# A change to a kernel

A Trainium2 kernel in raw Bass for eight cores. Each change is traced through the code before it is run; then its result is given, and at the end why.

## The inputs

From the reference program:

~~~python
kernel_name = 'mk_adj_resnorm_d1_adj_r2_6a1ece'
_drawn_inputs = setup_inputs
def setup_inputs(seed: int=0):
    np.random.seed(seed)
    _w = jnp.asarray
    def _rec_inputs():
        import jax
        import jax.numpy as jnp
        _gk = jax.random.key(seed)
        x = -9.806e-05 + 1 * jax.random.normal(jax.random.fold_in(_gk, 1), (8192, 128), jnp.float32)
        _a = jax.random.bernoulli(jax.random.fold_in(_gk, 2), 0.00195312, (8192, 8192))
        _a = jnp.logical_or(_a, jnp.eye(8192, dtype=bool))
        _af = _a.astype(jnp.float32)
        adj = _af
        return (x, adj)
    x, adj = _rec_inputs()
    def _L0_gnn_setup():
        import jax, jax.numpy as jnp
        import numpy as np
        N, F_IN, HEADS, F_OUT = (2048, 128, 4, 32)
        DENSITY = 0.05
        key = jax.random.key(seed)
        k_x, k_adj, k_w, k_as, k_ad, k_b = jax.random.split(key, 6)
        x = jax.random.normal(k_x, (N, F_IN), dtype=jnp.float32)
        adj = (jax.random.uniform(k_adj, (N, N)) < DENSITY).astype(jnp.float32)
        adj = jnp.maximum(adj, jnp.eye(N, dtype=jnp.float32))
        weight = jax.random.normal(k_w, (HEADS * F_OUT, F_IN), dtype=jnp.float32) * 0.1
        att_src = jax.random.normal(k_as, (1, HEADS, F_OUT), dtype=jnp.float32) * 0.1
        att_dst = jax.random.normal(k_ad, (1, HEADS, F_OUT), dtype=jnp.float32) * 0.1
        bias = jax.random.normal(k_b, (HEADS * F_OUT,), dtype=jnp.float32) * 0.1
        return {'x': x, 'adj_matrix': adj, 'weight': weight, 'att_src': att_src, 'att_dst': att_dst, 'bias': bias}
    _L0_gnn_all = _L0_gnn_setup()
    _L0_gnn_in = {k: v for k, v in _L0_gnn_all.items() if k in ('weight', 'att_src', 'att_dst', 'bias')}
    del _L0_gnn_all
    return {'x': x, 'adj': adj, 'L0_gnn_weight': _L0_gnn_in['weight'], 'L0_gnn_att_src': _L0_gnn_in['att_src'], 'L0_gnn_att_dst': _L0_gnn_in['att_dst'], 'L0_gnn_bias': _L0_gnn_in['bias']}
def setup_inputs(seed=0):
    import zlib
    import numpy as np
    out = dict(_drawn_inputs(seed))
    spreads = {}
    factors = {}
    for name, (base, spread) in spreads.items():
        noise = np.random.default_rng([zlib.crc32(name.encode()), seed]).standard_normal(out[name].shape)
        drawn = base * np.exp(spread * noise) if base else spread * noise
        out[name] = jnp.asarray(drawn.astype(out[name].dtype))
    for name, factor in factors.items():
        out[name] = (out[name] * factor).astype(out[name].dtype)
    return out
~~~

## The kernel

This version passes the check below.

~~~python
import numpy as np
import concourse.bass as bass
from concourse import mybir
from contextlib import ExitStack
F32 = mybir.dt.float32
F16 = mybir.dt.float16
F8 = mybir.dt.float8e4
I32 = mybir.dt.int32
ALU = mybir.AluOpType
ACT = mybir.ActivationFunctionType
AX = mybir.AxisListType
CORES = 8
P = 128
UT = 2
def gat_residual_layernorm(nc, xT, x_own, adj, weights, att_cols, bias, out):
    FEAT, N = xT.shape
    OWN = x_own.shape[0]
    HEADS = 4
    PASSES = 2
    HP = HEADS // PASSES
    FO = FEAT // HEADS
    TILES = N // P
    BLKS = OWN // P
    UNITS = TILES // UT
    TOTAL = PASSES * UNITS
    VW = FO + 1
    PW = 2 * VW
    HALF = HP * PW
    RW = HP * VW
    SETS = HP + 1
    ROW = HEADS * VW
    BANK = 512
    MAXIMA = HEADS + 2
    HBANK = 4
    HBANKS = 4
    NMASK = 9
    EDGE = [1, 3]
    CH = 4
    CHUNKS = TILES // CH
    PART_TILES = [4, 4] + [8] * (TILES // 8 - 1) + [8] * (TILES // 8) * (PASSES - 1)
    PARTS = len(PART_TILES)
    PART_START = [sum(PART_TILES[:n]) for n in range(PARTS + 1)]
    PART_UNIT = [t // UT for t in PART_START]
    PART_OF = [max(n for n in range(PARTS) if PART_UNIT[n] <= k) for k in range(PASSES * (TILES // UT))]
    WIDE = max(PART_TILES)
    FIRST = PART_TILES[0]
    QC = FIRST * HP
    QU = UT * HP
    NF = 2
    NV = 3
    CAST_FROM = 10
    XLOADS = [512, 512, 1024, 1024, 1024, 1024, 1024, 1024, 512, 512]
    X_AHEAD = 3
    S_EARLY = 14
    DCOLS = ROW + HEADS
    SIGN_SHIFT = 3
    FLAG = 2.0 ** -5
    TOP = 2.0 ** 15
    EPS = 1e-5
    PAIRS = [(j, h) for h in range(HP) for j in range(UT)]
    DBC_AFTER = [1, 2]
    PIECE = BANK
    NEGATED_EARLY = 2
    EARLY_COMPARES = ((4, 0, 0), (5, 0, 1), (6, 1, 0), (7, 1, 1), (8, 2, 0), (9, 2, 1), (10, 3, 0), (11, 3, 1))
    EARLY_SIGNS = ((9, 0), (13, 0), (17, 1), (21, 1), (25, 2), (29, 2))
    FIRST_PACK = 13
    EARLY_UNITS = 4
    LEAD = 2
    ADJ_FIRST = 2
    X_BEFORE_ADJ = 6
    RES_BEHIND = 4
    ADJ_HALF = UNITS // 2
    WEIGHTS_AT = 10
    BIAS_AT = 26
    SUMS_AT = 1
    EARLY_SIGNED = 3
    FIRST_ENDS = 8
    ENDS_AT = 4
    WARM = 28
    WA_WARM = 8
    KEEP_WARM = 12
    GROUPS = [(0, 2), (2, 3), (5, 3)]
    SCALAR_NORMS = 2
    def vector_pairs(k):
        if k < UNITS:
            return PAIRS[:1] if k > 4 and k % 2 else PAIRS[:2]
        if k < UNITS + 5 or k >= TOTAL - 3:
            return PAIRS[:2]
        return PAIRS[:1] if k < UNITS + 14 or k % 2 else PAIRS[:2]
    def scalar_pairs(k):
        return [p for p in PAIRS if p not in vector_pairs(k)]
    ctx = ExitStack()
    with ctx:
        def sb(name, shape, dt):
            return ctx.enter_context(nc.sbuf_tensor(name, shape, dt))
        def sem(name):
            return ctx.enter_context(nc.semaphore(name))
        x_all = sb("x_all", [P, N], F32)
        adj_low = sb("adj_low", [P, ADJ_HALF, UT, OWN], F8)
        adj_high = x_all[:, :].bitcast(F8).rearrange("p (u j m) -> p u j m", u=UNITS - ADJ_HALF, j=UT)
        def adj_unit(u):
            return adj_low[:, u, :, :] if u < ADJ_HALF else adj_high[:, u - ADJ_HALF, :, :]
        mask8 = sb("mask8", [P, NMASK, HP, UT, OWN], F8)
        mask_words = (mask8[:, :, :, :, :].rearrange("p q h j m -> p (q h j m)").bitcast(I32)
                      .rearrange("p (q h w) -> p q h w", q=NMASK, h=HP))
        d_bc = sb("d_bc", [P, HEADS, OWN], F32)
        hp = sb("hp", [P, PASSES, TILES * RW], F32)
        hq = hp[:, :, :].rearrange("p s (q v) -> p (s q) v", v=VW)
        raw = hp[:, 0, 0:BLKS * SETS * 2 * PW].rearrange("p (b k c) -> p b k c", b=BLKS, k=SETS)
        fbuf = sb("fbuf", [P, NF, WIDE * HP, 2, VW], F32)
        vals = sb("vals", [P, NV, 2, WIDE, HALF], F16)
        x_res = sb("x_res", [P, BLKS, FEAT], F32)
        y = sb("y", [P, BLKS, FEAT], F32)
        nmean = sb("nmean", [P, BLKS], F32)
        rden = sb("rden", [P, BLKS, HP], F32)
        stats = sb("stats", [P, BLKS, PASSES, 6], F32)
        mv = sb("mv", [P, BLKS, 2], F32)
        rstd = sb("rstd", [P, BLKS], F32)
        halfpow = sb("halfpow", [P, BLKS], F32)
        bias_bc = sb("bias_bc", [P, FEAT], F32)
        SC = PASSES * TILES * HP
        s_all = sb("s_all", [P, SC], F32)
        neg_s = sb("neg_s", [P, SC], F32)
        s_shift = sb("s_shift", [P, SC], F32)
        e12 = sb("e12", [P, SC, 2], F32)
        d_col = sb("d_col", [P, HEADS, BLKS], F32)
        w_m = sb("w_m", [P, HEADS, BLKS], F32)
        x_top = sb("x_top", [P, len(XLOADS) + 1], F32)
        w_sum = sb("w_sum", [P, 1], F32)
        s_part = sb("s_part", [P, HEADS, 2], F32)
        mx = sb("mx", [P, MAXIMA], F32)
        mx_top = sb("mx_top", [MAXIMA, 1], F32)
        mx_diag = sb("mx_diag", [MAXIMA, MAXIMA], F32)
        mxa = sb("mxa", [P, MAXIMA], F32)
        bound = sb("bound", [P, 1], F32)
        hscale = sb("hscale", [P, 1], F32)
        mx_scale = sb("mx_scale", [MAXIMA, MAXIMA], F32)
        ident = sb("ident", [P, P], F32)
        ones = sb("ones", [MAXIMA, P], F32)
        zeros16 = sb("zeros16", [P, P], F16)
        warm = sb("warm", [P, 2], F32)
        w_in = sb("w_in", [P, 2, FEAT], F32)
        w_rhs = sb("w_rhs", [P, DCOLS], F32)
        w_heads = w_rhs[:, 0:ROW].rearrange("p (h v) -> p h v", h=HEADS)
        head_of = sb("head_of", [P, HEADS], F32)
        att_in = sb("att_in", [P, 2], F32)
        att = sb("att", [P, 2 * HEADS], F32)
        ps = ctx.enter_context(nc.psum_tensor("ps", [P, 8, BANK], F32))
        w_loaded = sem("w_loaded")
        att_loaded = sem("att_loaded")
        bias_loaded = sem("bias_loaded")
        res_loaded = sem("res_loaded")
        x_loaded = [sem(f"x_loaded{i}") for i in range(len(XLOADS))]
        a_loaded = [sem(f"a_loaded{i}") for i in range(UNITS)]
        out_stored = sem("out_stored")
        pool_const = sem("pool_const")
        consts_ready = sem("consts_ready")
        scale_ready = sem("scale_ready")
        half_ready = sem("half_ready")
        att_ready = sem("att_ready")
        wa_ready = sem("wa_ready")
        wa_copied = sem("wa_copied")
        dcol_copied = sem("dcol_copied")
        dbc_ready = sem("dbc_ready")
        dbc_scalar = sem("dbc_scalar")
        dbc_vector = sem("dbc_vector")
        h_ready = sem("h_ready")
        h_copied = sem("h_copied")
        s_copied = sem("s_copied")
        negated = sem("negated")
        reduced = sem("reduced")
        mx_ready = sem("mx_ready")
        mxT_ready = sem("mxT_ready")
        diag_ready = sem("diag_ready")
        mxa_ready = sem("mxa_ready")
        shifted = sem("shifted")
        ones_set = sem("ones_set")
        exps_ready = sem("exps_ready")
        exps_scaled = sem("exps_scaled")
        weights_ready = sem("weights_ready")
        weights_shifted = sem("weights_shifted")
        dve_step = sem("dve_step")
        first_f = sem("first_f")
        first_hi = sem("first_hi")
        first_lo = sem("first_lo")
        f_ready = sem("f_ready")
        hi_ready = sem("hi_ready")
        hi_cast = sem("hi_cast")
        lo_ready = sem("lo_ready")
        compared = sem("compared")
        signs_ready = sem("signs_ready")
        masks_ready = sem("masks_ready")
        units_done = sem("units_done")
        sums_done = sem("sums_done")
        sums_out = sem("sums_out")
        low_out = sem("low_out")
        first_end = sem("first_end")
        res_biased = sem("res_biased")
        zeros_ready = sem("zeros_ready")
        final_step = sem("final_step")
        var_ready = sem("var_ready")
        rstd_ready = sem("rstd_ready")
        nmean_ready = sem("nmean_ready")
        y_scaled = sem("y_scaled")
        y_ready = sem("y_ready")
        starts = [sum(XLOADS[:i]) for i in range(len(XLOADS) + 1)]
        LAST = slice((PASSES - 1) * HP * FO, FEAT)
        def block_sums(b):
            return ps[:, b, 0:SETS * 2 * PW].rearrange("p (k c) -> p k c", k=SETS)
        def totals(own):
            return raw[:, own, HP, 0:RW].rearrange("p b (h v) -> p b h v", h=HP)
        def masked(own, k):
            return raw[:, own, 0:HP, k * VW:(k + 1) * VW]
        def weights_of(own, i):
            return (w_m[:, i * HP:(i + 1) * HP, own].rearrange("p h b -> p b h").unsqueeze(3)
                    .to_broadcast([P, own.stop - own.start, HP, VW]))
        def factors(n, t0, t1):
            return fbuf[:, n % NF, t0 * HP:t1 * HP, :, :].rearrange("p (t h) k v -> p t (h k v)", t=t1 - t0)
        block = ctx.enter_context(nc.Block())
        @block.sync
        def _(sp):
            sp.dma_start(att_in[:, :], att_cols).then_inc(att_loaded, 16)
            for i in range(len(XLOADS)):
                sp.dma_start(x_all[:, starts[i]:starts[i + 1]], xT[:, starts[i]:starts[i + 1]]).then_inc(x_loaded[i], 16)
            sp.dma_start(bias_bc[:, :], bias.partition_broadcast(P)).then_inc(bias_loaded, 16)
            sp.wait_ge(a_loaded[RES_BEHIND], 16)
            sp.dma_start(x_res[:, :, :], x_own.rearrange("(b p) f -> p b f", p=P)).then_inc(res_loaded, 16)
            out_t = out.rearrange("(b p) f -> p b f", p=P)
            scaled = 0
            for e, (b0, nb) in enumerate(GROUPS):
                if e < SCALAR_NORMS:
                    scaled += nb
                    sp.wait_ge(y_scaled, scaled)
                else:
                    sp.wait_ge(y_ready, e - SCALAR_NORMS + 1)
                sp.dma_start(out_t[:, b0:b0 + nb, :], y[:, b0:b0 + nb, :]).then_inc(out_stored, 16)
            sp.wait_ge(out_stored, 16 * len(GROUPS))
        @block.tensor
        def _(pe):
            def zero_products(n, bank):
                for _ in range(n):
                    nc.tensor.matmul(ps[:, bank, 0:P], zeros16[:, :], zeros16[:, :], start=True, stop=True)
            pe.wait_ge(zeros_ready, 1)
            zero_products(WARM, 1)
            pe.wait_ge(w_loaded, 16)
            pe.wait_ge(att_ready, 1)
            nc.tensor.matmul(ps[:, 0, 0:2 * HEADS], w_in[:, 0, :], att[:, :], start=True, stop=True).then_inc(wa_ready, 1)
            zero_products(WA_WARM, 1)
            pe.wait_ge(wa_copied, 1)
            def spread_target(i, bank):
                h, half = divmod(i, 2)
                nc.tensor.matmul(ps[:, bank, :], w_rhs[:, ROW + h:ROW + h + 1].to_broadcast([P, P]),
                                 x_all[:, half * PIECE:(half + 1) * PIECE], start=True, stop=True).then_inc(dbc_ready, 1)
            loads = 0
            for c in range(CHUNKS):
                while starts[loads] < (c + 1) * CH * P:
                    pe.wait_ge(x_loaded[loads], 16)
                    loads += 1
                if c >= HBANKS // 2:
                    pe.wait_ge(h_copied, 2 * (c - HBANKS // 2 + 1))
                cols = DCOLS if c * CH < BLKS else ROW
                for j in range(CH):
                    t = c * CH + j
                    last = nc.tensor.matmul(ps[:, HBANK + (2 * c + j // 2) % HBANKS, j % 2 * DCOLS:j % 2 * DCOLS + cols],
                                            x_all[:, t * P:(t + 1) * P], w_rhs[:, 0:cols], start=True, stop=True)
                    if j % 2:
                        last.then_inc(h_ready, 1)
                if c in DBC_AFTER:
                    h = DBC_AFTER.index(c)
                    spread_target(2 * h, 2 - 2 * h)
                    spread_target(2 * h + 1, 3 - 2 * h)
            pe.wait_ge(dbc_scalar, 2)
            pe.wait_ge(dbc_vector, 2)
            spread_target(4, 2)
            pe.wait_ge(mx_ready, 1)
            nc.tensor.transpose(ps[0:MAXIMA, 0, 0:P], mx[:, :], ident[:, :]).then_inc(mxT_ready, 1)
            spread_target(5, 3)
            pe.wait_ge(diag_ready, 1)
            nc.tensor.matmul(ps[:, 1, 0:MAXIMA], ones[:, :], mx_diag[:, :], start=True, stop=True).then_inc(mxa_ready, 1)
            pe.wait_ge(h_copied, 2 * CHUNKS)
            spread_target(6, 6)
            spread_target(7, 7)
            zero_products(KEEP_WARM, 0)
            def open_block(i, b):
                if i:
                    pe.wait_ge(sums_out, b + 1)
                elif b == 2:
                    pe.wait_ge(dbc_scalar, 4)
                elif b == 6:
                    pe.wait_ge(dbc_vector, 3)
                elif b == 7:
                    pe.wait_ge(dbc_scalar, 5)
                nc.tensor.matmul(ps[:, b, 0:1], zeros16[:, :], zeros16[:, 0:1], start=True, stop=False, skip_group_check=True)
            def close_block(b):
                nc.tensor.matmul(ps[:, b, 0:1], zeros16[:, :], zeros16[:, 0:1],
                                 start=False, stop=True, skip_group_check=True).then_inc(sums_done, 1)
            def await_unit(k):
                if k < PART_UNIT[1]:
                    pe.wait_ge(first_lo, k + 1)
                elif k in PART_UNIT:
                    pe.wait_ge(lo_ready, PART_OF[k])
                pe.wait_ge(masks_ready, k + 1)
            def products(k, b):
                u = k % UNITS
                m = slice(b * P, (b + 1) * P)
                n = PART_OF[k]
                for j in range(UT):
                    v = vals[:, n % NV, :, (k - PART_UNIT[n]) * UT + j, :]
                    nc.tensor.matmul(ps[:, b, HP * 2 * PW:SETS * 2 * PW].rearrange("p (l h v) -> p l h v", l=2, h=HP),
                                     adj_unit(u)[:, j, m], v.rearrange("p l (h w) -> p l h w", h=HP)[:, :, :, 0:VW],
                                     start=False, stop=False, skip_group_check=True)
                    for h in range(HP):
                        last = nc.tensor.matmul(ps[:, b, h * 2 * PW:(h + 1) * 2 * PW].rearrange("p (l w) -> p l w", l=2),
                                                mask8[:, k % NMASK, h, j, m], v[:, :, h * PW:(h + 1) * PW],
                                                start=False, stop=False, skip_group_check=True)
                return last
            for i in range(PASSES):
                for u in range(UNITS - EDGE[i]):
                    k = i * UNITS + u
                    await_unit(k)
                    for b in range(BLKS):
                        if u == 0:
                            open_block(i, b)
                        last = products(k, b)
                    last.then_inc(units_done, 1)
                for b in range(BLKS):
                    for u in range(UNITS - EDGE[i], UNITS):
                        k = i * UNITS + u
                        if b == 0:
                            await_unit(k)
                        last = products(k, b)
                        if b == BLKS - 1:
                            last.then_inc(units_done, 1)
                    close_block(b)
        @block.scalar
        def _(act):
            act.dma_start(w_in[:, :, :], weights).then_inc(w_loaded, 16)
            act.wait_ge(consts_ready, 1)
            nc.scalar.activation(warm[:, 1:2], ident[:, 0:1], ACT.Exp)
            def sign(k, j, h):
                i, u = divmod(k, UNITS)
                at = (i * TILES + u * UT + j) * HP + h
                return nc.scalar.activation(mask8[:, k % NMASK, h, j, :], d_bc[:, i * HP + h, :],
                                            ACT.Sign, bias=s_all[:, at:at + 1], saturate=False)
            def copy_target(i, bank):
                h, half = divmod(i, 2)
                act.wait_ge(dbc_ready, i + 1)
                nc.scalar.copy(d_bc[:, h, half * PIECE:(half + 1) * PIECE], ps[:, bank, :]).then_inc(dbc_scalar, 1)
            turn = 0
            for n in range(2 * CHUNKS):
                act.wait_ge(h_ready, n + 1)
                tiles = ps[:, HBANK + n % HBANKS, 0:2 * DCOLS].rearrange("p (t w) -> p t w", t=2)
                if 2 * n < BLKS:
                    nc.scalar.copy(d_col[:, :, 2 * n:2 * n + 2].rearrange("p h t -> p t h"), tiles[:, :, ROW:DCOLS]).then_inc(dcol_copied, 1)
                nc.scalar.copy(hp[:, :, 2 * n * RW:(2 * n + 2) * RW].rearrange("p s (t w) -> p t s w", t=2),
                               tiles[:, :, 0:ROW].rearrange("p t (s w) -> p t s w", s=PASSES)).then_inc(h_copied, 1)
                if n % 2 and n // 2 in DBC_AFTER:
                    copy_target(2 * DBC_AFTER.index(n // 2), 2 - 2 * DBC_AFTER.index(n // 2))
                for at, k in EARLY_SIGNS:
                    if at == n:
                        j, h = scalar_pairs(k)[turn % 2]
                        act.wait_ge(s_copied, 2)
                        act.wait_ge(dbc_vector, h + 1)
                        act.wait_ge(dbc_scalar, h + 1)
                        last = sign(k, j, h)
                        if turn % 2:
                            last.then_inc(signs_ready, 1)
                        turn += 1
            copy_target(4, 2)
            copy_target(5, 3)
            act.wait_ge(shifted, 1)
            nc.scalar.activation(e12[:, 0:QC, 0], s_shift[:, 0:QC], ACT.Exp).then_inc(exps_ready, 1)
            nc.scalar.activation(e12[:, 0:QC, 1], s_shift[:, 0:QC], ACT.Exp, scale=0.2).then_inc(exps_ready, 1)
            def high_parts(n):
                if n >= NV:
                    act.wait_ge(units_done, PART_UNIT[n - NV + 1])
                act.wait_ge(f_ready, n)
                tiles = PART_TILES[n]
                nc.scalar.copy(vals[:, n % NV, 0, 0:tiles, :], factors(n, 0, tiles)).then_inc(hi_ready, 1)
            def signs(k):
                if k >= NMASK:
                    act.wait_ge(units_done, k - NMASK + 1)
                for j, h in scalar_pairs(k):
                    last = sign(k, j, h)
                last.then_inc(signs_ready, 1)
            def evacuate(b):
                act.wait_ge(sums_done, b + 1)
                nc.scalar.copy(raw[:, b, :, :], block_sums(b)).then_inc(sums_out, 1)
            for u in range(FIRST // UT):
                act.wait_ge(first_f, u + 1)
                nc.scalar.copy(vals[:, 0, 0, u * UT:(u + 1) * UT, :], factors(0, u * UT, (u + 1) * UT)).then_inc(first_hi, 1)
            copy_target(7, 7)
            act.wait_ge(shifted, 2)
            nc.scalar.activation(e12[:, QC:SC, 0], s_shift[:, QC:SC], ACT.Exp).then_inc(exps_ready, 1)
            nc.scalar.activation(e12[:, QC:SC, 1], s_shift[:, QC:SC], ACT.Exp, scale=0.2).then_inc(exps_ready, 1)
            high_parts(1)
            for k in range(EARLY_SIGNED, TOTAL):
                if k == UNITS:
                    act.wait_ge(dbc_vector, 3)
                signs(k)
                if k == EARLY_SIGNED:
                    high_parts(2)
                elif k + 3 in PART_UNIT[3:CAST_FROM]:
                    high_parts(PART_OF[k + 3])
                if k == WEIGHTS_AT + 1:
                    act.wait_ge(weights_shifted, 1)
                    nc.scalar.activation(w_m[:, :, :], w_m[:, :, :], ACT.Exp, scale=0.8).then_inc(weights_ready, 1)
                if k == UNITS + SUMS_AT:
                    for b in range(BLKS):
                        evacuate(b)
            def scale_group(e):
                b0, nb = GROUPS[e]
                act.wait_ge(nmean_ready, e + 1)
                for o in range(b0, b0 + nb):
                    nc.scalar.activation(y[:, o, :], y[:, o, :], ACT.Identity, bias=nmean[:, o:o + 1],
                                         scale=rstd[:, o:o + 1]).then_inc(y_scaled, 1)
            act.wait_ge(first_end, FIRST_ENDS)
            for b0, nb in GROUPS:
                for b in range(b0, b0 + nb):
                    act.wait_ge(sums_done, BLKS + b + 1)
                    nc.scalar.copy(raw[:, b, :, PW:2 * PW], block_sums(b)[:, :, PW:2 * PW]).then_inc(low_out, 1)
            for e in range(SCALAR_NORMS):
                scale_group(e)
        @block.vector
        def _(dve):
            steps = [0]
            def link(ins):
                steps[0] += 1
                ins.then_inc(dve_step, 1)
                dve.wait_ge(dve_step, steps[0])
            nc.vector.memset(zeros16[:, :], 0.0).then_inc(zeros_ready, 1)
            nc.vector.memset(ones[:, :], 1.0)
            nc.vector.memset(x_top[:, len(XLOADS):len(XLOADS) + 1], 1.0)
            dve.wait_ge(consts_ready, 1)
            dve.wait_ge(att_loaded, 16)
            for k in range(2):
                last = nc.vector.tensor_scalar(att[:, k * HEADS:(k + 1) * HEADS], head_of[:, :], att_in[:, k:k + 1], None, ALU.mult)
            last.then_inc(att_ready, 1)
            dve.wait_ge(w_loaded, 16)
            nc.vector.tensor_copy(w_heads[:, :, 0:FO], w_in[:, 1, :].rearrange("f (h v) -> f h v", h=HEADS))
            dve.wait_ge(wa_ready, 1)
            nc.vector.tensor_copy(w_heads[:, :, FO], ps[:, 0, 0:HEADS])
            nc.vector.tensor_copy(w_rhs[:, ROW:DCOLS], ps[:, 0, HEADS:2 * HEADS]).then_inc(wa_copied, 1)
            link(nc.vector.tensor_reduce(w_sum[:, :], w_in[:, 0, :], axis=AX.X, op=ALU.add, apply_absolute_value=True))
            nc.vector.tensor_scalar(mx[:, HEADS + 1:MAXIMA], w_sum[:, :], 1.0, None, ALU.max)
            s_tiles = s_all[:, :].rearrange("p (s t h) -> p s t h", s=PASSES, h=HP)
            s_in_hp = hq[:, :, FO].rearrange("p (s t h) -> p s t h", s=PASSES, h=HP)
            def largest_s(t0, t1, to):
                return nc.vector.tensor_reduce(s_part[:, :, to].rearrange("p (s h) -> p s h", s=PASSES),
                                               s_in_hp[:, :, t0:t1, :].rearrange("p s t h -> p s h t"), axis=AX.X, op=ALU.max)
            def compare(k, pairs):
                i, u = divmod(k, UNITS)
                for j, h in pairs:
                    at = (i * TILES + u * UT + j) * HP + h
                    last = nc.vector.tensor_scalar(mask8[:, k % NMASK, h, j, :], d_bc[:, i * HP + h, :],
                                                   neg_s[:, at:at + 1], 0.5, ALU.is_gt, ALU.subtract, saturate=False)
                return last
            def pack_unit(k):
                if k < UNITS:
                    dve.wait_ge(a_loaded[k], 16)
                dve.wait_ge(compared, k + 1)
                dve.wait_ge(signs_ready, k + 1)
                flags = mask_words[:, k % NMASK, :, :]
                adj_words = adj_unit(k % UNITS).rearrange("p j m -> p (j m)").bitcast(I32)
                nc.vector.scalar_tensor_tensor(flags, flags, SIGN_SHIFT,
                                               adj_words.unsqueeze(1).to_broadcast([P, HP, UT * OWN // 4]),
                                               ALU.logical_shift_right, ALU.bitwise_and).then_inc(masks_ready, 1)
            def negate_s(t0, t1, i):
                at = slice((i * TILES + t0) * HP, (i * TILES + t1) * HP)
                return nc.vector.tensor_scalar(neg_s[:, at], s_all[:, at], -1.0, None, ALU.mult)
            loads = 0
            for c in range(CHUNKS):
                while loads < len(XLOADS) and starts[loads] < min((c + X_AHEAD) * CH * P, N):
                    dve.wait_ge(x_loaded[loads], 16)
                    nc.vector.tensor_reduce(x_top[:, loads:loads + 1], x_all[:, starts[loads]:starts[loads + 1]], axis=AX.X,
                                            op=ALU.max, apply_absolute_value=True).then_inc(reduced, 1)
                    loads += 1
                dve.wait_ge(h_copied, 2 * (c + 1))
                if c == CHUNKS - 1:
                    largest_s(S_EARLY * CH, TILES, 1).then_inc(reduced, 1)
                nc.vector.tensor_copy(s_tiles[:, :, c * CH:(c + 1) * CH, :], s_in_hp[:, :, c * CH:(c + 1) * CH, :]).then_inc(s_copied, 1)
                if c in DBC_AFTER:
                    h = DBC_AFTER.index(c)
                    dve.wait_ge(dbc_ready, 2 * h + 2)
                    nc.vector.tensor_copy(d_bc[:, h, PIECE:OWN], ps[:, 3 - 2 * h, :]).then_inc(dbc_vector, 1)
                if c == S_EARLY - 1:
                    largest_s(0, S_EARLY * CH, 0).then_inc(reduced, 1)
                if c == NEGATED_EARLY:
                    dve.wait_ge(s_copied, EARLY_UNITS * UT // CH)
                    negate_s(0, EARLY_UNITS * UT, 0).then_inc(negated, 1)
                for at, k, pair in EARLY_COMPARES:
                    if at == c:
                        dve.wait_ge(negated, 1)
                        j, h = vector_pairs(k)[pair]
                        dve.wait_ge(dbc_scalar, h + 1)
                        dve.wait_ge(dbc_vector, h + 1)
                        last = compare(k, [(j, h)])
                        if pair == len(vector_pairs(k)) - 1:
                            last.then_inc(compared, 1)
                if c == FIRST_PACK:
                    pack_unit(0)
                if c == CHUNKS - 2:
                    dve.wait_ge(reduced, len(XLOADS) + 1)
                    nc.vector.tensor_reduce(mx[:, HEADS:HEADS + 1], x_top[:, :], axis=AX.X, op=ALU.max)
            dve.wait_ge(reduced, len(XLOADS) + 2)
            nc.vector.tensor_reduce(mx[:, 0:HEADS], s_part[:, :, :], axis=AX.X, op=ALU.max).then_inc(mx_ready, 1)
            dve.wait_ge(s_copied, CHUNKS)
            negate_s(EARLY_UNITS * UT, TILES, 0)
            negate_s(0, TILES, 1).then_inc(negated, 1)
            dve.wait_ge(mxT_ready, 1)
            dve.wait_ge(scale_ready, 1)
            link(nc.vector.tensor_reduce(mx_top[:, :], ps[0:MAXIMA, 0, 0:P], axis=AX.X, op=ALU.max))
            nc.vector.tensor_scalar(mx_diag[:, :], mx_scale[:, :], mx_top[:, :], None, ALU.mult).then_inc(diag_ready, 1)
            dve.wait_ge(mxa_ready, 1)
            def shift(maxima, t0, t1, passes):
                return nc.vector.tensor_tensor(
                    s_shift[:, :].rearrange("p (s t h) -> p s t h", s=PASSES, h=HP)[:, passes, t0:t1, :], s_tiles[:, passes, t0:t1, :],
                    maxima.rearrange("p (s h) -> p s h", s=PASSES)[:, passes, :].unsqueeze(2)
                    .to_broadcast([P, passes.stop - passes.start, t1 - t0, HP]), ALU.subtract)
            shift(ps[:, 1, 0:HEADS], 0, CH, slice(0, 1)).then_inc(shifted, 1)
            link(nc.vector.tensor_copy(mxa[:, :], ps[:, 1, 0:MAXIMA]))
            link(nc.vector.tensor_tensor(bound[:, :], mxa[:, HEADS:HEADS + 1], mxa[:, HEADS + 1:MAXIMA], ALU.mult))
            link(nc.vector.reciprocal(hscale[:, :], bound[:, :]))
            dve.wait_ge(ones_set, 1)
            dve.wait_ge(exps_ready, 2)
            for u in range(FIRST // UT):
                pairs = slice(u * QU, (u + 1) * QU)
                for k in range(2):
                    last = nc.vector.scalar_tensor_tensor(fbuf[:, 0, pairs, k, :], hq[:, pairs, :], hscale[:, :],
                                                          e12[:, pairs, k].unsqueeze(2).to_broadcast([P, QU, VW]), ALU.mult, ALU.mult)
                last.then_inc(first_f, 1)
            def first_low_parts(u):
                tiles = slice(u * UT, (u + 1) * UT)
                dve.wait_ge(first_hi, u + 1)
                nc.vector.tensor_tensor(vals[:, 0, 1, tiles, :], factors(0, u * UT, (u + 1) * UT),
                                        vals[:, 0, 0, tiles, :], ALU.subtract).then_inc(first_lo, 1)
            first_low_parts(0)
            shift(mxa[:, 0:HEADS], CH, TILES, slice(0, 1))
            shift(mxa[:, 0:HEADS], 0, TILES, slice(1, PASSES)).then_inc(shifted, 1)
            first_low_parts(1)
            dve.wait_ge(dbc_ready, 7)
            nc.vector.tensor_copy(d_bc[:, 3, 0:PIECE], ps[:, 6, :]).then_inc(dbc_vector, 1)
            def low_parts(n):
                if n < CAST_FROM:
                    dve.wait_ge(hi_ready, n)
                else:
                    dve.wait_ge(hi_cast, 16 * (n - CAST_FROM + 1))
                tiles = PART_TILES[n]
                nc.vector.tensor_tensor(vals[:, n % NV, 1, 0:tiles, :], factors(n, 0, tiles),
                                        vals[:, n % NV, 0, 0:tiles, :], ALU.subtract).then_inc(lo_ready, 1)
            def product(n):
                if n == NF:
                    dve.wait_ge(first_lo, FIRST // UT)
                elif n > NF:
                    dve.wait_ge(lo_ready, n - NF)
                q = slice(PART_START[n] * HP, PART_START[n + 1] * HP)
                shape = [P, q.stop - q.start, 2, VW]
                nc.vector.tensor_tensor(fbuf[:, n % NF, 0:shape[1], :, :], hq[:, q, :].unsqueeze(2).to_broadcast(shape),
                                        e12[:, q, :].unsqueeze(3).to_broadcast(shape), ALU.mult).then_inc(f_ready, 1)
            def compare_unit(k):
                if k >= TOTAL:
                    return
                if k >= NMASK:
                    dve.wait_ge(units_done, k - NMASK + 1)
                if k == UNITS:
                    dve.wait_ge(dbc_scalar, 5)
                    dve.wait_ge(dbc_vector, 3)
                compare(k, vector_pairs(k)).then_inc(compared, 1)
            everything = slice(0, BLKS)
            first = y[:, :, 0:HP * FO].rearrange("p b (h v) -> p b h v", h=HP)
            def end_first_pass(at):
                total = totals(everything)
                if at == 0:
                    dve.wait_ge(sums_out, BLKS)
                    last = nc.vector.tensor_tensor(raw[:, :, :, 0:PW], raw[:, :, :, 0:PW], raw[:, :, :, PW:2 * PW], ALU.add)
                elif at == 1:
                    dve.wait_ge(first_end, 1)
                    for h in range(HP):
                        last = nc.vector.scalar_tensor_tensor(total[:, :, h, :], total[:, :, h, :], FLAG, masked(everything, 0)[:, :, h, :],
                                                              ALU.mult, ALU.subtract)
                elif at == 2:
                    dve.wait_ge(weights_ready, 1)
                    dve.wait_ge(first_end, 2)
                    last = nc.vector.tensor_tensor(total, total, weights_of(everything, 0), ALU.mult)
                elif at == 3:
                    dve.wait_ge(first_end, 3)
                    last = nc.vector.tensor_tensor(total, total, masked(everything, 1), ALU.add)
                elif at == 4:
                    dve.wait_ge(first_end, 4)
                    last = nc.vector.reciprocal(rden[:, :, :], total[:, :, :, FO])
                elif at == 5:
                    dve.wait_ge(first_end, 5)
                    last = nc.vector.tensor_tensor(first, total[:, :, :, 0:FO], rden[:, :, :].unsqueeze(3).to_broadcast([P, BLKS, HP, FO]), ALU.mult)
                elif at == 6:
                    dve.wait_ge(res_biased, 1)
                    dve.wait_ge(first_end, 6)
                    last = nc.vector.tensor_tensor(y[:, :, 0:HP * FO], y[:, :, 0:HP * FO], x_res[:, :, 0:HP * FO], ALU.add)
                else:
                    dve.wait_ge(first_end, 7)
                    for b in range(BLKS):
                        last = nc.vector.bn_stats(stats[:, b, 0, :], y[:, b, 0:HP * FO])
                last.then_inc(first_end, 1)
            dve.wait_ge(exps_ready, 4)
            nc.vector.tensor_scalar(e12[:, QC:SC, :], e12[:, QC:SC, :], hscale[:, :], None, ALU.mult).then_inc(exps_scaled, 1)
            dve.wait_ge(exps_scaled, 1)
            product(1)
            dve.wait_ge(negated, 2)
            pack_unit(1)
            low_parts(1)
            product(2)
            for k in range(2, TOTAL):
                compare_unit(k + LEAD)
                if k == WEIGHTS_AT:
                    dve.wait_ge(dcol_copied, BLKS // 2)
                    nc.vector.tensor_tensor(w_m[:, :, :], d_col[:, :, :], mxa[:, 0:HEADS].unsqueeze(2).to_broadcast([P, HEADS, BLKS]),
                                            ALU.add).then_inc(weights_shifted, 1)
                if k == BIAS_AT:
                    dve.wait_ge(bias_loaded, 16)
                    dve.wait_ge(res_loaded, 16)
                    nc.vector.tensor_tensor(x_res[:, :, :], x_res[:, :, :], bias_bc[:, :].unsqueeze(1).to_broadcast([P, BLKS, FEAT]),
                                            ALU.add).then_inc(res_biased, 1)
                if k + 1 in PART_UNIT[2:PARTS]:
                    n = PART_OF[k + 1]
                    low_parts(n)
                    if n + 1 < PARTS:
                        product(n + 1)
                pack_unit(k)
                if 0 <= k - UNITS - ENDS_AT < FIRST_ENDS:
                    end_first_pass(k - UNITS - ENDS_AT)
            done = [0]
            done_of = [0] * len(GROUPS)
            def step(e, ins):
                done[0] += 1
                done_of[e] = done[0]
                ins.then_inc(final_step, 1)
            def after_step(e):
                dve.wait_ge(final_step, done_of[e])
            def own_of(e):
                b0, nb = GROUPS[e]
                return slice(b0, b0 + nb)
            def add_parts(e):
                own = own_of(e)
                dve.wait_ge(low_out, own.stop)
                sums = ps[:, own, 0:SETS * 2 * PW].rearrange("p b (k c) -> p b k c", k=SETS)
                step(e, nc.vector.tensor_tensor(raw[:, own, :, 0:PW], sums[:, :, :, 0:PW], raw[:, own, :, PW:2 * PW], ALU.add))
            def subtract_masked(e):
                own = own_of(e)
                after_step(e)
                for h in range(HP):
                    last = nc.vector.scalar_tensor_tensor(totals(own)[:, :, h, :], totals(own)[:, :, h, :], FLAG,
                                                          masked(own, 0)[:, :, h, :], ALU.mult, ALU.subtract)
                step(e, last)
            def weigh(e):
                own = own_of(e)
                after_step(e)
                step(e, nc.vector.tensor_tensor(totals(own), totals(own), weights_of(own, PASSES - 1), ALU.mult))
            def add_masked(e):
                own = own_of(e)
                after_step(e)
                step(e, nc.vector.tensor_tensor(totals(own), totals(own), masked(own, 1), ALU.add))
            def invert(e):
                own = own_of(e)
                after_step(e)
                step(e, nc.vector.reciprocal(rden[:, own, :], totals(own)[:, :, :, FO]))
            def divide(e):
                own = own_of(e)
                after_step(e)
                step(e, nc.vector.tensor_tensor(y[:, own, LAST].rearrange("p b (h v) -> p b h v", h=HP), totals(own)[:, :, :, 0:FO],
                                                rden[:, own, :].unsqueeze(3).to_broadcast([P, own.stop - own.start, HP, FO]), ALU.mult))
            def residual(e):
                own = own_of(e)
                after_step(e)
                step(e, nc.vector.tensor_tensor(y[:, own, LAST], y[:, own, LAST], x_res[:, own, LAST], ALU.add))
            def moments(e):
                own = own_of(e)
                after_step(e)
                for b in range(own.start, own.stop):
                    last = nc.vector.bn_stats(stats[:, b, PASSES - 1, :], y[:, b, LAST])
                step(e, last)
            def variance(e):
                own = own_of(e)
                after_step(e)
                for b in range(own.start, own.stop):
                    last = nc.vector.bn_aggr(mv[:, b, :], stats[:, b, :, :].rearrange("p s c -> p (s c)"))
                step(e, last)
            def add_eps(e):
                own = own_of(e)
                after_step(e)
                nc.vector.tensor_scalar(rstd[:, own], mv[:, own, 1], EPS, None, ALU.add).then_inc(var_ready, 1)
            def negate_mean(e):
                own = own_of(e)
                dve.wait_ge(rstd_ready, e + 1)
                nc.vector.scalar_tensor_tensor(nmean[:, own], mv[:, own, 0], -1.0, rstd[:, own], ALU.mult, ALU.mult).then_inc(nmean_ready, 1)
            def normalize(e):
                own = own_of(e)
                dve.wait_ge(rstd_ready, e + 1)
                for b in range(own.start, own.stop):
                    last = nc.vector.tensor_scalar(y[:, b, :], y[:, b, :], mv[:, b, 0:1], rstd[:, b:b + 1], ALU.subtract, ALU.mult)
                last.then_inc(y_ready, 1)
            add_parts(0)
            subtract_masked(0)
            for e in range(len(GROUPS)):
                for stage in (weigh, add_masked, invert, divide, residual, moments, variance, add_eps):
                    stage(e)
                if e + 1 < len(GROUPS):
                    add_parts(e + 1)
                    subtract_masked(e + 1)
                if e < SCALAR_NORMS:
                    negate_mean(e)
                else:
                    normalize(e)
        @block.gpsimd
        def _(pool):
            nc.gpsimd.memset(ident[:, :], 0.0)
            nc.gpsimd.memset(head_of[:, :], 1.0).then_inc(pool_const, 1)
            pool.wait_ge(pool_const, 1)
            nc.gpsimd.affine_select(out=ident[:, :], in_=ident[:, :], compare_op=ALU.not_equal, fill=1.0, base=0,
                                    pattern=[[-1, P]], channel_multiplier=1)
            nc.gpsimd.affine_select(out=head_of[:, :], in_=head_of[:, :], compare_op=ALU.is_ge, fill=0.0, base=0,
                                    pattern=[[-FO, HEADS]], channel_multiplier=1).then_inc(pool_const, 1)
            pool.wait_ge(pool_const, 2)
            nc.gpsimd.affine_select(out=head_of[:, :], in_=head_of[:, :], compare_op=ALU.is_ge, fill=0.0, base=FO - 1,
                                    pattern=[[FO, HEADS]], channel_multiplier=-1).then_inc(consts_ready, 1)
            nc.gpsimd.tensor_copy(mx_scale[:, :], ident[0:MAXIMA, 0:MAXIMA]).then_inc(pool_const, 1)
            pool.wait_ge(pool_const, 3)
            nc.gpsimd.tensor_scalar(mx_scale[:, HEADS:HEADS + 1], mx_scale[:, HEADS:HEADS + 1], 1.0 / TOP, None, ALU.mult).then_inc(scale_ready, 1)
            nc.gpsimd.memset(halfpow[:, :], -0.5).then_inc(half_ready, 1)
            def load(u):
                pool.dma_start(adj_unit(u), adj[u]).then_inc(a_loaded[u], 16)
            pool.wait_ge(x_loaded[X_BEFORE_ADJ], 16)
            for u in range(ADJ_FIRST):
                load(u)
            pool.wait_ge(x_loaded[len(XLOADS) - 1], 16)
            for u in range(ADJ_FIRST, ADJ_HALF):
                load(u)
            pool.wait_ge(s_copied, CHUNKS)
            nc.gpsimd.memset(hq[:, :, FO], 1.0).then_inc(ones_set, 1)
            pool.wait_ge(reduced, len(XLOADS))
            pool.wait_ge(h_ready, 2 * CHUNKS)
            pool.wait_ge(dbc_ready, 2 * HEADS)
            for u in range(ADJ_HALF, UNITS):
                load(u)
            for n in range(CAST_FROM, PARTS):
                pool.wait_ge(f_ready, n)
                pool.wait_ge(units_done, PART_UNIT[n - NV + 1])
                tiles = PART_TILES[n]
                pool.dma_start(vals[:, n % NV, 0, 0:tiles, :], factors(n, 0, tiles)).then_inc(hi_cast, 16)
            pool.wait_ge(half_ready, 1)
            for e, (b0, nb) in enumerate(GROUPS):
                pool.wait_ge(var_ready, e + 1)
                nc.gpsimd.tensor_tensor(rstd[:, b0:b0 + nb], rstd[:, b0:b0 + nb], halfpow[:, b0:b0 + nb], ALU.pow).then_inc(rstd_ready, 1)
_ORDER = ["xT", "x_own", "adj", "weights", "att", "bias"]
def kernel(x, adj, L0_gnn_weight, L0_gnn_att_src, L0_gnn_att_dst, L0_gnn_bias):
    import concourse.bacc as bacc
    from concourse.bass_utils import run_bass_kernel_spmd
    x, adj, weight = np.asarray(x), np.asarray(adj), np.asarray(L0_gnn_weight)
    n, feat = x.shape
    own = n // CORES
    common = {
        "weights": np.ascontiguousarray(np.stack([weight, weight.T], axis=1)),
        "att": np.ascontiguousarray(np.stack([np.asarray(L0_gnn_att_src).reshape(feat),
                                              np.asarray(L0_gnn_att_dst).reshape(feat)], axis=1)),
        "bias": np.ascontiguousarray(np.asarray(L0_gnn_bias)),
    }
    maps = []
    for c in range(CORES):
        mine = slice(c * own, (c + 1) * own)
        order = (np.arange(n) + c * own) % n
        a = adj[order, mine].reshape(n // (UT * P), UT, P, own).transpose(0, 2, 1, 3)
        maps.append(dict(common, xT=np.ascontiguousarray(x[order].T), x_own=np.ascontiguousarray(x[mine]),
                         adj=np.ascontiguousarray(a)))
    nc = bacc.Bacc("TRN2", target_bir_lowering=False, num_devices=1)
    args = [nc.dram_tensor(f"in_{name}", maps[0][name].shape, mybir.dt.from_np(maps[0][name].dtype), kind="ExternalInput").ap()
            for name in _ORDER]
    args.append(nc.dram_tensor("out", (own, feat), F32, kind="ExternalOutput").ap())
    gat_residual_layernorm(nc, *args)
    r = run_bass_kernel_spmd(nc, [{f"in_{name}": a for name, a in m.items()} for m in maps], core_ids=list(range(CORES)))
    return np.concatenate([r.results[c]["out"] for c in range(CORES)], axis=0)
~~~

## The check

Each version is built for the chip and then run in the instruction-level simulator with its race detector on. The run must end, and the outputs must be finite and agree with the reference within bounds. A version can fail by a data race, a semaphore race, a deadlock, NaN or inf, wrong values, a read of memory that it has not written, or a refusal by the build. The simulator fills memory that was never written with NaN and refuses most reads of bytes that still belong to an earlier tile.

## Change 1, to the kernel above

~~~diff
--- before.py
+++ after.py
@@ -48,7 +48,7 @@
     QU = UT * HP
     NF = 2
     NV = 3
-    CAST_FROM = 10
+    CAST_FROM = 12
     XLOADS = [512, 512, 1024, 1024, 1024, 1024, 1024, 1024, 512, 512]
     X_AHEAD = 3
     S_EARLY = 14
@@ -74,8 +74,9 @@
     BIAS_AT = 26
     SUMS_AT = 1
     EARLY_SIGNED = 3
-    FIRST_ENDS = 8
-    ENDS_AT = 4
+    FIRST_ENDS = 2
+    INVERT_AT = 11
+    MOMENTS_AT = 15
     WARM = 28
     WA_WARM = 8
     KEEP_WARM = 12
@@ -86,7 +87,7 @@
             return PAIRS[:1] if k > 4 and k % 2 else PAIRS[:2]
         if k < UNITS + 5 or k >= TOTAL - 3:
             return PAIRS[:2]
-        return PAIRS[:1] if k < UNITS + 14 or k % 2 else PAIRS[:2]
+        return PAIRS[:1] if k % 2 else PAIRS[:2]
     def scalar_pairs(k):
         return [p for p in PAIRS if p not in vector_pairs(k)]
     ctx = ExitStack()
@@ -195,6 +196,7 @@
         sums_out = sem("sums_out")
         low_out = sem("low_out")
         first_end = sem("first_end")
+        pool_end = sem("pool_end")
         res_biased = sem("res_biased")
         zeros_ready = sem("zeros_ready")
         final_step = sem("final_step")
@@ -214,6 +216,8 @@
         def weights_of(own, i):
             return (w_m[:, i * HP:(i + 1) * HP, own].rearrange("p h b -> p b h").unsqueeze(3)
                     .to_broadcast([P, own.stop - own.start, HP, VW]))
+        everything = slice(0, BLKS)
+        first = y[:, :, 0:HP * FO].rearrange("p b (h v) -> p b h v", h=HP)
         def factors(n, t0, t1):
             return fbuf[:, n % NF, t0 * HP:t1 * HP, :, :].rearrange("p (t h) k v -> p t (h k v)", t=t1 - t0)
         block = ctx.enter_context(nc.Block())
@@ -566,39 +570,13 @@
                     dve.wait_ge(dbc_scalar, 5)
                     dve.wait_ge(dbc_vector, 3)
                 compare(k, vector_pairs(k)).then_inc(compared, 1)
-            everything = slice(0, BLKS)
-            first = y[:, :, 0:HP * FO].rearrange("p b (h v) -> p b h v", h=HP)
-            def end_first_pass(at):
-                total = totals(everything)
-                if at == 0:
-                    dve.wait_ge(sums_out, BLKS)
-                    last = nc.vector.tensor_tensor(raw[:, :, :, 0:PW], raw[:, :, :, 0:PW], raw[:, :, :, PW:2 * PW], ALU.add)
-                elif at == 1:
-                    dve.wait_ge(first_end, 1)
-                    for h in range(HP):
-                        last = nc.vector.scalar_tensor_tensor(total[:, :, h, :], total[:, :, h, :], FLAG, masked(everything, 0)[:, :, h, :],
-                                                              ALU.mult, ALU.subtract)
-                elif at == 2:
-                    dve.wait_ge(weights_ready, 1)
-                    dve.wait_ge(first_end, 2)
-                    last = nc.vector.tensor_tensor(total, total, weights_of(everything, 0), ALU.mult)
-                elif at == 3:
-                    dve.wait_ge(first_end, 3)
-                    last = nc.vector.tensor_tensor(total, total, masked(everything, 1), ALU.add)
-                elif at == 4:
-                    dve.wait_ge(first_end, 4)
-                    last = nc.vector.reciprocal(rden[:, :, :], total[:, :, :, FO])
-                elif at == 5:
-                    dve.wait_ge(first_end, 5)
-                    last = nc.vector.tensor_tensor(first, total[:, :, :, 0:FO], rden[:, :, :].unsqueeze(3).to_broadcast([P, BLKS, HP, FO]), ALU.mult)
-                elif at == 6:
-                    dve.wait_ge(res_biased, 1)
-                    dve.wait_ge(first_end, 6)
-                    last = nc.vector.tensor_tensor(y[:, :, 0:HP * FO], y[:, :, 0:HP * FO], x_res[:, :, 0:HP * FO], ALU.add)
-                else:
-                    dve.wait_ge(first_end, 7)
-                    for b in range(BLKS):
-                        last = nc.vector.bn_stats(stats[:, b, 0, :], y[:, b, 0:HP * FO])
+            def invert_first():
+                dve.wait_ge(pool_end, 5)
+                nc.vector.reciprocal(rden[:, :, :], totals(everything)[:, :, :, FO]).then_inc(first_end, 1)
+            def first_moments():
+                dve.wait_ge(pool_end, 7)
+                for b in range(BLKS):
+                    last = nc.vector.bn_stats(stats[:, b, 0, :], y[:, b, 0:HP * FO])
                 last.then_inc(first_end, 1)
             dve.wait_ge(exps_ready, 4)
             nc.vector.tensor_scalar(e12[:, QC:SC, :], e12[:, QC:SC, :], hscale[:, :], None, ALU.mult).then_inc(exps_scaled, 1)
@@ -625,8 +603,10 @@
                     if n + 1 < PARTS:
                         product(n + 1)
                 pack_unit(k)
-                if 0 <= k - UNITS - ENDS_AT < FIRST_ENDS:
-                    end_first_pass(k - UNITS - ENDS_AT)
+                if k == UNITS + INVERT_AT:
+                    invert_first()
+                if k == UNITS + MOMENTS_AT:
+                    first_moments()
             done = [0]
             done_of = [0] * len(GROUPS)
             def step(e, ins):
@@ -740,11 +720,32 @@
             pool.wait_ge(dbc_ready, 2 * HEADS)
             for u in range(ADJ_HALF, UNITS):
                 load(u)
-            for n in range(CAST_FROM, PARTS):
+            def cast_high_parts(n):
                 pool.wait_ge(f_ready, n)
                 pool.wait_ge(units_done, PART_UNIT[n - NV + 1])
                 tiles = PART_TILES[n]
                 pool.dma_start(vals[:, n % NV, 0, 0:tiles, :], factors(n, 0, tiles)).then_inc(hi_cast, 16)
+            total = totals(everything)
+            pool.wait_ge(sums_out, BLKS)
+            nc.gpsimd.tensor_tensor(raw[:, :, :, 0:PW], raw[:, :, :, 0:PW], raw[:, :, :, PW:2 * PW], ALU.add).then_inc(pool_end, 1)
+            pool.wait_ge(pool_end, 1)
+            nc.gpsimd.tensor_scalar(total, total, FLAG, None, ALU.mult).then_inc(pool_end, 1)
+            pool.wait_ge(pool_end, 2)
+            nc.gpsimd.tensor_tensor(total, total, masked(everything, 0), ALU.subtract).then_inc(pool_end, 1)
+            pool.wait_ge(weights_ready, 1)
+            pool.wait_ge(pool_end, 3)
+            nc.gpsimd.tensor_tensor(total, total, weights_of(everything, 0), ALU.mult).then_inc(pool_end, 1)
+            pool.wait_ge(pool_end, 4)
+            nc.gpsimd.tensor_tensor(total, total, masked(everything, 1), ALU.add).then_inc(pool_end, 1)
+            cast_high_parts(CAST_FROM)
+            pool.wait_ge(first_end, 1)
+            nc.gpsimd.tensor_tensor(first, total[:, :, :, 0:FO], rden[:, :, :].unsqueeze(3).to_broadcast([P, BLKS, HP, FO]),
+                                    ALU.mult).then_inc(pool_end, 1)
+            pool.wait_ge(res_biased, 1)
+            pool.wait_ge(pool_end, 6)
+            nc.gpsimd.tensor_tensor(y[:, :, 0:HP * FO], y[:, :, 0:HP * FO], x_res[:, :, 0:HP * FO], ALU.add).then_inc(pool_end, 1)
+            for n in range(CAST_FROM + 1, PARTS):
+                cast_high_parts(n)
             pool.wait_ge(half_ready, 1)
             for e, (b0, nb) in enumerate(GROUPS):
                 pool.wait_ge(var_ready, e + 1)
~~~

### Trace

1. Hunks in order.
 - `CAST_FROM` 10 to 12 moves parts 10 and 11 from the Pool DMA cast to ScalarE (`vals`, `fbuf`, `hi_ready`, `hi_cast`).
 - `FIRST_ENDS` becomes 2. `ENDS_AT` goes; `INVERT_AT = 11` and `MOMENTS_AT = 15` arrive.
 - `vector_pairs` gives VectorE two pairs on even k from 38 to 44.
 - A semaphore `pool_end` is added.
 - `everything` and `first` move to the outer scope.
 - The eight-stage `end_first_pass` is replaced by `invert_first` and `first_moments` on VectorE.
 - The k loop calls them at 43 and 47.
 - The Pool block gains seven instructions on `raw`, `rden`, `y`, `x_res` and `w_m`, and its casts are split around them.

2. Constants. N=8192 gives TILES=64, UNITS=32, TOTAL=64, BLKS=8. `PART_TILES` is 4,4, seven 8s, eight 8s, so PARTS=17. `PART_UNIT` is 0,2,4,8,12,16,20,24,28,32,36,40,44,48,52,56,60,64.

3. Do the high parts match their counters? ScalarE runs `high_parts(1)`, `high_parts(2)` at k=3, then `PART_UNIT[3:CAST_FROM]`, units 8 to 40, which is n=3 at k=5 up to n=10 at k=33 and n=11 at k=37. `hi_ready` ends at 11. `low_parts(n)` waits for n when n<12, else `16 * (n - 11)`: part 12 wants 16, part 16 wants 80. Pool issues casts 12 to 16, five DMAs, 80. Counts agree.

4. Could two casts in flight mix on `hi_cast`? Cast n+1 waits `f_ready` n+1, from `product(n + 1)`, issued after `low_parts(n)`, whose wait already needed cast n in full. Only one is outstanding.

5. Slot reuse in `vals` for n=10, slot 1: `high_parts(10)` waits `units_done` 28, so units 24 to 27 of part 7 are done; PE itself waited `lo_ready` 7, so VectorE's read of that slot is ordered too. For n=11 the wait is 32, part 8 being units 28 to 31. Cast 12, slot 0, waits 36, part 9 being units 32 to 35. Nothing overlaps.

6. Slot reuse in `fbuf`: `product(12)` writes slot 0 after `lo_ready` 10, and `low_parts(10)` waited `hi_ready` 10, so ScalarE's read is over. `product(13)` likewise follows part 11. `product(14)` follows `lo_ready` 12, behind `hi_cast` 16.

7. Does ScalarE now block itself before evacuating? At k=33 the order is `signs(33)` (units_done 25), `high_parts(10)` (units_done 28, `f_ready` 10), then `evacuate`. `product(10)` is issued in VectorE's k=31 trip, after `low_parts(9)`, which needs `hi_ready` 9 from ScalarE k=29. None depends on `sums_out`. The first pass closes with masks 32, packed in that same k=31 trip. At k=37 `high_parts(11)` needs `f_ready` 11 from VectorE k=35, whose `low_parts(10)` needs only step k=33 of ScalarE. This progresses.

8. Pair split. The lists are one or two for VectorE and three or two for ScalarE, complementary by `scalar_pairs`, never empty; `compared` and `signs_ready` still rise once per unit. k=38 now has two compares and two signs. Are the marks interchangeable? Except at a tie, where d + s is exactly 0, Sign gives bytes 0x38 or 0xB8, compare 0x30 or 0xB0. After a shift by 3 and an AND with adjacency 0x38 the positive ones give 0, the negative ones 0x10, which is 2^-5, `FLAG`. Low three bits are zero, so no neighbour byte leaks in. Same value either way, ties aside. Early units are below 32 and unchanged.

9. Pool operands. All are SBUF, fp32, starting at partition 0: `raw[:, :, :, 0:PW]` is [128,8,3,66]; `total` and both `masked` views are [128,8,2,33]; `weights_of` and `rden` broadcast with step 0 to [128,8,2,33] and [128,8,2,32]; `first` is [128,8,2,32]. At most three free dimensions. No PSUM operand appears, as the Trainium skill's PSUM page requires of GpSimd. In-place outputs coincide exactly with their first input, and the first add's second input is the disjoint columns 66 to 131.

10. Arithmetic. Formerly total*FLAG - masked0; now `tensor_scalar` multiplies and `tensor_tensor` subtracts in that order. Then weights, plus masked1, reciprocal, product, residual: same formula. Both halves of `raw` are written by `evacuate`, and `sums_out` 8 precedes the first read.

11. Pool to Pool ordering. The Trainium skill's GPSIMD page says consecutive Pool instructions do not order the Q7 cores. Each dependent one waits: 1 before the scaling, 2 before the subtract, 3 before the weights, 4 before the add, `first_end` 1 (itself behind `pool_end` 5) before the product, 6 before the residual. Every threshold can be met only by the finished chain.

12. Cross-engine cycle? VectorE k=43: `compare_unit(45)` wants units_done 37; `low_parts(12)` wants cast 12; `product(13)`; pack; `invert_first` wants `pool_end` 5. Pool reaches 5 from `sums_out` and `weights_ready` (ScalarE k=11) alone, then cast 12 from `f_ready` 12 (VectorE k=39) and units_done 36. Cast 12 stands before `pool.wait_ge(first_end, 1)`, so the low part is released before the inversion is demanded.

13. VectorE k=47: `low_parts(13)` wants cast 13, behind `pool_end` 6 and 7. Those need `first_end` 1 from k=43 and `res_biased` from k=26. Cast 13 needs `f_ready` 13 (k=43) and units_done 40, whose masks are already packed. Then `first_moments` waits 7, already requested. Later casts: n=16 waits units_done 52 and `f_ready` 16 from k=55, ahead of `low_parts(16)` at k=59. No cycle.

14. Waits lost with the removed block: `sums_out`, `weights_ready`, `res_biased` on VectorE. Later VectorE reads of `w_m`, `x_res` and writes of `raw` come after `pool_end` 5 or 7, and Pool passed those semaphores earlier, so the order carries over. Second-pass `invert` rewrites `rden` after `pool_end` 7, past Pool's read.

15. Does ScalarE's second-pass copy into `raw[:, b, :, PW:2 * PW]` meet Pool still reading? It waits `first_end` 2, which needs `first_moments`, behind `pool_end` 7. `y` columns 0 to 63 written by Pool reach ScalarE through VectorE's `nmean_ready`, after the same wait. Ordered. The moved names have definitions before use, and `ENDS_AT` has no remaining use.

16. Weighing. No fault was found in counts, slots, ordering or legality. The riskiest new access is Pool's in-place chain on `raw` against ScalarE's later overwrite; `dve.wait_ge(pool_end, 7)` followed by `act.wait_ge(first_end, FIRST_ENDS)` closes it. The forecast is a pass.

Verdict before the run: it passes the check (chance of passing: 92 in 100).

### Result

The version passed the check. It also gave the right result on a Trainium2 chip.

## Why change 1 passed

A near version deadlocked:

~~~text
DeadlockException: Deadlock detected!
simulate(): machine quiescent with 55 timeline(s) still parked — deadlock:
  core 0 I-2387: parked on SemWait { wait: SyncWait { sync_type: semaphore, id: 183, ant_name: Some("masks_ready"), wait_mode: sem_ge_imm, wait_value: Some(44), wait_reg: None }, receive_overhead_ns: 29 }
  core 0 I-2404: parked on Dev
~~~

From that version to this one:

~~~diff
--- before.py
+++ after.py
@@ -721,4 +721,9 @@
             for u in range(ADJ_HALF, UNITS):
                 load(u)
+            def cast_high_parts(n):
+                pool.wait_ge(f_ready, n)
+                pool.wait_ge(units_done, PART_UNIT[n - NV + 1])
+                tiles = PART_TILES[n]
+                pool.dma_start(vals[:, n % NV, 0, 0:tiles, :], factors(n, 0, tiles)).then_inc(hi_cast, 16)
             total = totals(everything)
             pool.wait_ge(sums_out, BLKS)
@@ -733,4 +738,5 @@
             pool.wait_ge(pool_end, 4)
             nc.gpsimd.tensor_tensor(total, total, masked(everything, 1), ALU.add).then_inc(pool_end, 1)
+            cast_high_parts(CAST_FROM)
             pool.wait_ge(first_end, 1)
             nc.gpsimd.tensor_tensor(first, total[:, :, :, 0:FO], rden[:, :, :].unsqueeze(3).to_broadcast([P, BLKS, HP, FO]),
@@ -739,9 +745,6 @@
             pool.wait_ge(pool_end, 6)
             nc.gpsimd.tensor_tensor(y[:, :, 0:HP * FO], y[:, :, 0:HP * FO], x_res[:, :, 0:HP * FO], ALU.add).then_inc(pool_end, 1)
-            for n in range(CAST_FROM, PARTS):
-                pool.wait_ge(f_ready, n)
-                pool.wait_ge(units_done, PART_UNIT[n - NV + 1])
-                tiles = PART_TILES[n]
-                pool.dma_start(vals[:, n % NV, 0, 0:tiles, :], factors(n, 0, tiles)).then_inc(hi_cast, 16)
+            for n in range(CAST_FROM + 1, PARTS):
+                cast_high_parts(n)
             pool.wait_ge(half_ready, 1)
             for e, (b0, nb) in enumerate(GROUPS):
~~~

The fragile place is VectorE's k=43 trip. There `low_parts(12)` waits `hi_cast` 16 before `pack_unit(43)` and before `invert_first()`. Cast 12 is a Pool DMA, and Pool itself waits `first_end` 1, which `invert_first()` gives; `first_moments()` also increments `first_end`, but only in trip k=47.

In this version `cast_high_parts(CAST_FROM)` stands ahead of `pool.wait_ge(first_end, 1)`. It needs `f_ready` 12, from VectorE's k=39 trip, and `units_done` 36, neither of which needs the inversion. VectorE therefore gets `hi_cast` 16, packs unit 43, and then inverts. Cast 13 may stand after the product and the residual add, because `low_parts(13)` comes only at k=47, past `invert_first()`.

The near version kept every cast in the loop below the `pool_end` chain. Pool held at `first_end` 1 and VectorE at `hi_cast` 16, so `pack_unit(43)` never ran. The tensor queue's `await_unit(43)` asks for `masks_ready` 44, exactly the wait printed for I-2387. The printed text breaks off before naming the Pool and VectorE waits, so that pair is read from the code.

The deciding rule comes from the code: each engine block issues in order, so a wait must not stand before the instruction whose result its signaller needs first.

The trace in hindsight. The forecast was right. Step 12 decided it: it puts `low_parts(12)` ahead of `invert_first` in trip 43 and finds cast 12 before Pool's wait on `first_end`. Step 13 completes it for casts 13 to 16. Recounted were the `PART_UNIT` list, the `hi_ready` total of 11, the `hi_cast` total of 80, the `units_done` thresholds 28, 32, 36, 40 and 52, the mask bytes and the operand shapes. Step 16 ranked the overwrite of `raw` as the main risk, while the near run broke on the cast order that step 12 had closed. No step rested on a left-out line. The simulator and chip runs agree with the absence of a cycle; the chip run of the near version is not run.

To carry over. When work moves onto a queue that also issues DMAs for another engine, list both queues in order around each new cross wait, and check that every DMA the other engine awaits before its signal is issued before this queue waits for that signal.
